# A change to a kernel

A Trainium2 kernel in raw Bass. Each change is traced through the code before it is run; then its result is given, and at the end why.

## The inputs

From the reference program:

~~~python
kernel_name = 'mk_xattn_ffn_d1_seqx_r4_75c39f'
~~~

The reference program's inputs, by name, type and shape:

~~~text
x: float32 [8, 256, 512]
ctx_2048: float32 [8, 256, 512]
L0_xattn_theta_w: float32 [128, 256]
L0_xattn_theta_b: float32 [128]
L0_xattn_phi_w: float32 [128, 256]
L0_xattn_phi_b: float32 [128]
L0_xattn_g_w: float32 [128, 256]
L0_xattn_g_b: float32 [128]
L0_xattn_ln_gamma: float32 [128, 512]
L0_xattn_ln_beta: float32 [128, 512]
L0_xattn_out_w: float32 [256, 128]
L0_xattn_out_b: float32 [256]
L0_ffn_gate_w: float32 [32, 512]
L0_ffn_w_gate: float32 [32, 512, 192]
L0_ffn_w_up: float32 [32, 512, 192]
L0_ffn_w_down: float32 [32, 192, 512]
~~~

## The kernel

This version passes the check below. Parts that the changes do not touch are left out, as marked.

~~~python
from contextlib import ExitStack
import concourse.bass as bass
from concourse import mybir
F32 = mybir.dt.float32
ALU = mybir.AluOpType
ACT = mybir.ActivationFunctionType
AX_X = mybir.AxisListType.X
P = 128
EPS = 1e-5
TOPK = 8
LOWEST = -3.0e38
F32R = mybir.dt.float32r
BF16 = mybir.dt.bfloat16
I32 = mybir.dt.int32
def build(nc, x, ctx2, theta_w, theta_b, phi_w, phi_b, g_w, g_b, gamma, beta, out_w, out_b,
          gate_w, w_gate, w_up, w_down, out):
    NB, D, T = x.shape
    L = theta_w.shape[0]
    E, H, I = w_gate.shape
    U = D // P
    NG = NB * U
    TC = T // P
    HC = H // P
    I2 = I - P
    VARH_AFTER = 2
    WARM, WARM_FIRST = 20, 28
    EARLY = 6
    EARLY_LAST = (5, 3)
    LATE = 6
    assert L == P and H == T
    TOK = NB * D
    REGION = P + TOK
    NT = TOK * TOPK // P + E
    RW = H + E + 1
    LEAST = TOK * TOPK // P
    NTX = NT + 4
    SPARE = E * REGION
    WCOLS = HC * 2 * I + 2 * H
    GU_END, DA_END = HC * 2 * I, HC * 2 * I + H
# ... lines 40 to 42 left out
    with ExitStack() as es:
        def sb(name, shape, dt=F32):
            return es.enter_context(nc.sbuf_tensor(name, shape, dt))
        def sem(name):
            return es.enter_context(nc.semaphore(name))
        bank = [es.enter_context(nc.psum_tensor(f"bank{i}", [P, 512], F32)) for i in range(8)]
        THETA, PHI, GPROJ, ATT = 4, 5, 6, 7
        OUTP = (PHI, THETA)
        x_all = sb("x_all", [P, NG, T])
        ctx_all = sb("ctx_all", [P, NG, T])
        xnTb = sb("xnTb", [P, U, HC, P])
        token_no = sb("token_no", [P, NG], I32)
        ident = sb("ident", [P, P])
# ... lines 56 to 80 left out
        raw_gate = probT[0:E, 3, :]
        last_rows = prob[:].rearrange("p a t -> p (a t)")[:, 0:U * RW].rearrange("p (u w) -> p u w", u=U)
        y_sb = ctx_all[:, 0:4, :]
        xg = ctx_all[:, 4:9, :].rearrange("p g t -> p (g t)")[:, 0:4 * RW].rearrange("p (s w) -> p s w", s=4)
        sil = probT[:, 0:2, 0:I]
        act = probT[:, 2:4, 0:I]
        bnO = sb("bnO", [P, 6])
# ... lines 88 to 96 left out
        row_f = hB[0:1, 0:NTX]
        is_first, is_middle, next_f = (hR[0:1, i * NTX:(i + 1) * NTX] for i in range(3))
# ... lines 99 to 139 left out
        n_turns = sb("n_turns", [1, 2], I32)
# ... lines 141 to 144 left out
        x_row = sb("x_row", [1, NTX], I32)
        expert_of = sb("expert_of", [1, NTX], I32)
        tile_needs = sb("tile_needs", [1, NTX, 2], I32)
        next_expert = sb("next_expert", [1, NTX], I32)
        to_split = sb("to_split", [1, NTX, 2], I32)
        first_tile = sb("first_tile", [1, NTX], I32)
        tile_token = sb("tile_token", [P, 4], I32)
        w_raw = sb("w_raw", [P, 2, WCOLS])
        w_hi = sb("w_hi", [P, 2, WCOLS], F32R)
        w_lo = sb("w_lo", [P, 2, WCOLS], F32R)
        xT_hi = sb("xT_hi", [P, 2, H], F32R)
        xT_lo = sb("xT_lo", [P, 2, H], F32R)
        aA_hi = sb("aA_hi", [P, 2, P], F32R)
        aA_lo = sb("aA_lo", [P, 2, P], F32R)
        aB = sb("aB", [P, 2, P], F32R)
        x_sorted = nc.dram_tensor("x_sorted", [SPARE + P, RW], F32, kind="Internal").ap()
# ... lines 161 to 171 left out
        gate_up_hi gate_up_ready down_hi down_ready xT_done xT_hi_ready xT_lo_ready gu_done sil_ready act_ready
        actT_done aT_hi_ready aT_lo_ready y_done y_evac dve_passed pool_passed act_passed sp_passed""".split()
        S = {n: sem(n) for n in names}
        xg_loaded = [sem(f"xg_loaded{i}") for i in range(4)]
        last_scattered = [sem(f"last_scattered{k}") for k in range(TOPK)]
        added = [sem(f"added{i}") for i in range(4)]
        block = es.enter_context(nc.Block())
        def is_last(b):
            return type(b) is int and b == NB - 1
        def wait(eng, name, value):
            if type(value) is not int or value > 0:
                eng.wait_ge(S[name], value)
        def wait_apart(eng, passed, *waits):
            for on, value in waits:
                if type(value) is not int or value > 0:
                    eng.wait_ge(on, value)
                    eng.sem_inc(S[passed], 1)
        def run_steps(eng, step):
            step(-1, False, False, False, True, True)
            step(0, False, False, True, True, True)
# ... lines 192 to 197 left out
            step(NB + 1, True, False, False, False, False)
        def run_tiles(eng, step):
            turns = load_turns(eng)
            for k in range(5):
                step(0, k, k > 0)
            with eng.Fori(1, NT // 4) as four:
                with eng.If(four < turns):
                    for k in range(1, 5):
                        step(four, k, True)
            return turns
        def quarter(four, k):
            return four + k // 4
        def is_before(four, k, first):
            return type(four) is int and 4 * four + k < first
        def load_turns(eng):
            return eng.value_load(n_turns[0:1, 0:1], min_val=LEAST // 4, max_val=NT // 4)
        def wait_added(eng, passed):
            eng.wait_ge(S["tables_ready"], 1)
            turns = load_turns(eng)
            wait_apart(eng, passed, *((added[i], 16 * turns) for i in range(4)))
        def split_cols(w, h, lo, hi):
            return w[:, bass.ds(h, 1), lo:hi].rearrange("p a (c h) -> p (a c) h", h=H)
        def load_split(eng, regs, j):
            found, e, h = regs
            eng.reg_load([found, h], to_split[0:1, bass.ds(j, 1), :].rearrange("p a b -> p (a b)"))
            eng.reg_alu(e, found, 0, ALU.max)
            return eng.snap(e, min_val=0, max_val=E - 1), eng.snap(h, min_val=0, max_val=1)
        def split_registers(eng, name):
            return [eng.alloc_register(f"{name}_{part}") for part in ("found", "expert", "half")]
        @block.sync
        def _(sp):
            def load_batch(b):
                sp.dma_start(x_all[:, bass.ds(U * b, U), :], x_v[:, bass.ds(U * b, U), :]).then_inc(S["batch_loaded"], 16)
                sp.dma_start(ctx_all[:, bass.ds(U * b, U), :], ctx_v[:, bass.ds(U * b, U), :]).then_inc(S["batch_loaded"], 16)
            def load_raw(e, s):
                gate_up = w_raw[:, s, 0:GU_END].rearrange("p (c i) -> p c i", c=HC)
                sp.dma_start(gate_up[:, :, 0:I], w_gate[bass.ds(e, 1), :, :].rearrange("a (c p) i -> p (a c) i", p=P)).then_inc(S["raw_loaded"], 16)
                sp.dma_start(gate_up[:, :, I:2 * I], w_up[bass.ds(e, 1), :, :].rearrange("a (c p) i -> p (a c) i", p=P)).then_inc(S["raw_loaded"], 16)
                sp.dma_start(w_raw[:, s, GU_END:DA_END], w_down[bass.ds(e, 1), 0:P, :].rearrange("a p h -> (a p) h")).then_inc(S["raw_loaded"], 16)
                for at in (0, I2):
                    sp.dma_start(w_raw[at:at + I2, s, DA_END:WCOLS], w_down[bass.ds(e, 1), P:I, :].rearrange("a p h -> (a p) h")).then_inc(S["raw_loaded"], 16)
            def store_rows(b):
                wait_apart(sp, "sp_passed", (S["x2_done"], U * b + U))
                sp.dma_start(out_v[:, bass.ds(U * b, U), :], x_all[:, bass.ds(U * b, U), :]).then_inc(S["rows_stored"], 16)
            load_batch(0)
            sp.wait_ge(S["batch_loaded"], 32)
            load_batch(1)
            load_raw(0, 0)
            sp.wait_ge(S["batch_loaded"], 64)
            load_batch(2)
            sp.wait_ge(S["raw_loaded"], 80)
            load_raw(1, 1)
            sp.wait_ge(S["batch_loaded"], 96)
            load_batch(3)
            sp.wait_ge(S["const_ready"], 7)
            sp.dma_start(x_sorted[0:SPARE, :].rearrange("(e r) h -> r e h", e=E)[0:P],
                         pad_rows[:].rearrange("p (a h) -> p a h", a=1).to_broadcast([P, E, RW])).then_inc(S["pad_zeroed"], 16)
            sp.dma_start(x_sorted[SPARE:SPARE + P, :], pad_rows[:]).then_inc(S["pad_zeroed"], 16)
            with sp.Fori(4, NB) as b:
                sp.wait_ge(S["batch_loaded"], 32 * b)
                sp.wait_ge(S["mv1_ready"], b)
                load_batch(b)
                store_rows(b - 4)
            with sp.Fori(NB - 4, NB) as b:
                store_rows(b)
            sp.dma_start(out[TOK:TOK + P, :], zero_rows).then_inc(S["rows_stored"], 16)
            for e in (2, 3):
                sp.wait_ge(S["gate_up_ready"], e - 1)
                sp.wait_ge(S["down_ready"], e - 1)
                sp.wait_ge(S["raw_loaded"], 80 * e)
                sp.wait_ge(S["xT_done"], 2 * e - 1)
                load_raw(e, e % 2)
            with sp.Fori(2, E // 2) as pair:
                for s in range(2):
                    wait_apart(sp, "sp_passed", (S["gate_up_ready"], 2 * pair + s - 1), (S["down_ready"], 2 * pair + s - 1), (S["raw_loaded"], 160 * pair + 80 * s))
                    load_raw(2 * pair + s, s)
            wait_added(sp, "sp_passed")
        @block.gpsimd
        def _(pool):
            pool.memset(ident[:], 0.0).then_inc(S["const_zero"], 1)
            pool.memset(mean_mat[:], 1.0 / P).then_inc(S["const_ready"], 1)
            pool.memset(eps[:], EPS).then_inc(S["const_ready"], 1)
# ... lines 280 to 282 left out
            pool.memset(ones_b[:], 1.0).then_inc(S["const_ready"], 1)
            pool.memset(neg_half[:], -0.5).then_inc(S["const_ready"], 1)
            pool.memset(mask_sum[:], 0.0).then_inc(S["const_ready"], 1)
            pool.memset(pad_rows[:], 0.0).then_inc(S["const_zero"], 1)
            pool.iota(token_no[:], [[P, NG]], base=0, channel_multiplier=1).then_inc(S["consts_i"], 1)
            pool.wait_ge(S["const_zero"], 2)
            pool.iota(pad_rows[:, RW - 1:RW].bitcast(I32), [[0, 1]], base=TOK, channel_multiplier=1).then_inc(S["const_ready"], 1)
            pool.iota(rowbase_i[:], [[REGION, E]], base=P, channel_multiplier=0).then_inc(S["consts_i"], 1)
            pool.iota(tile_no_i[:], [[1, NTX]], base=0, channel_multiplier=0).then_inc(S["consts_i"], 1)
            pool.wait_ge(S["const_ready"], 7)
            pool.wait_ge(S["consts_i"], 3)
# ... lines 294 to 313 left out
            def step(b, old, prev, cur, nxt, nxt2):
                if nxt and not cur:
                    pow_rstd(var1, rstd1, "rstd_ready", ("var1_ready", b + 2))
                if prev:
                    output_rstd(b)
                if old:
                    scatter(b - 2, 0, 0, EARLY)
                if nxt2 and prev:
                    pow_rstd(var12[:], rstd12[:], "rstd_ready", ("var1_ready", b + 3), ("var2_ready", b))
                elif nxt2:
                    pow_rstd(var1, rstd1, "rstd_ready", ("var1_ready", b + 3))
                elif prev:
                    pow_rstd(var2, rstd2, "rstd_ready", ("var2_ready", b))
                if old:
                    scatter(b - 2, 0, EARLY, TOPK)
                    scatter(b - 2, 1, 0, TOPK)
# ... lines 330 to 353 left out
            scatter(NB - 2, 0, EARLY_LAST[1], TOPK)
            wait_apart(pool, "pool_passed", (S["slots_ready1"], NB - 1), (S["xn2_kept1"], NB - 1))
            for k in reversed(range(LATE, TOPK)):
                scatter_column(xn2_kept, slots, 1, k, S["scattered1"])
            for k in reversed(range(TOPK)):
                if k < LATE:
                    scatter_column(xn2_kept, slots, 1, k, last_scattered[k])
                for u in range(U):
                    if k == TOPK - 1:
                        wait_apart(pool, "pool_passed", (S[f"slots_ready{u}"], NB), (S[f"xn2_kept{u}"], NB))
                    scatter_column(last_rows, last_slots, u, k, last_scattered[k])
            pool.wait_ge(S["tables_ready"], 1)
            pool.wait_ge(S["rows_stored"], 16 * (NB + 1))
            first_reg = pool.alloc_register("first")
            def add_tile(four, k):
                j, i = 4 * four + k, k % 4
                pool.reg_load(first_reg, first_tile[0:1, bass.ds(j, 1)])
                with pool.If(pool.snap(first_reg, min_val=0, max_val=1) > 0):
                    wait_apart(pool, "pool_passed", *((added[n], 16 * quarter(four, k) + 16 * (n < i)) for n in range(4)))
                wait_apart(pool, "pool_passed", (S["y_evac"], j + 1))
                pool.indirect_dma_start(out=out, out_offset=bass.IndirectOffsetOnAxis(ap=tile_token[:, i:i + 1], axis=0),
                                        in_=y_sb[:, i, :], in_offset=None, compute_op=ALU.add).then_inc(added[i], 16)
            def ffn(four, k, prev):
                if not is_before(four, k, 2):
                    add_tile(four, k - 2)
            run_tiles(pool, ffn)
            add_tile(pool.value_load(n_turns[0:1, 1:2], min_val=LEAST // 4 - 1, max_val=NT // 4 - 1), 3)
        @block.scalar
        def _(act_e):
            act_e.dma_start(raw_proj[:, 0, :], theta_w).then_inc(S["proj_loaded"], 16)
# ... lines 384 to 404 left out
            def step(b, old, prev, cur, nxt, nxt2):
                if cur:
                    if prev:
                        act_e.wait_ge(S["pt_done"], TC * b)
                    for t in range(TC):
                        act_e.wait_ge(S["rowmax_ready"], TC * b + t + 1)
                        act_e.activation(prob[:, t, :], bank[t][:], ACT.Exp, bias=nmax[:, t:t + 1],
                                         accum_out=esum[:, t:t + 1]).then_inc(S["exp_ready"], 1)
                if nxt:
                    if cur:
                        act_e.wait_ge(S["scores_done"], TC * b + TC)
                    act_e.wait_ge(S["phi_done"], b + 2)
                    act_e.activation(phX[:], bank[PHI][:], ACT.Identity, bias=ph_b[:]).then_inc(S["phi_ready"], 1)
                if cur:
                    act_e.wait_ge(S["erec_ready"], b + 1)
                    for t in range(TC):
                        m = act_e.activation(prob[:, t, :], prob[:, t, :], ACT.Copy, scale=erec[:, t:t + 1])
                    m.then_inc(S["pn_ready"], 1)
                if prev:
                    act_e.wait_ge(S["hB_ready"], b)
                    wait(act_e, "outp_done", U * b - U)
                    act_e.activation(hR[:], hB[:], ACT.Relu).then_inc(S["h_ready"], 1)
                if nxt:
                    evac_theta(b + 1)
                if old:
                    keep_rows(b - 2, 1)
                if cur:
                    if prev:
                        act_e.wait_ge(S["pv_done"], b)
                    for s in range(TC):
                        act_e.wait_ge(S["pt_done"], TC * b + s + 1)
                        act_e.activation(probT[:, s, :], bank[s % 2][:], ACT.Copy).then_inc(S["pt_copied"], 1)
                if prev:
                    for u in range(U):
                        act_e.wait_ge(S["xnT_done"], U * b - U + u + 1)
                        wait(act_e, "logits_done", U * b - U)
                        act_e.activation(xnTb[:, u, :, :], bank[2 + u][:].rearrange("p (c t) -> p c t", c=HC), ACT.Copy).then_inc(S["xnT_ready"], 1)
                    act_e.wait_ge(S["zl_ready"], b)
                    act_e.wait_ge(S["xn2_ready"], U * b)
                    wait(act_e, "slots_ready1", b - 1)
                    act_e.activation(ez[:], zl[:], ACT.Exp).then_inc(S["ez_ready"], 1)
                    keep_rows(b - 1, 0)
            run_steps(act_e, step)
            act_e.activation(act_table[:, 1:2], eps[:], ACT.Silu)
            def split_down_hi(e, h):
                wait_apart(act_e, "act_passed", (S["raw_loaded"], 80 * (e + 1)))
                act_e.activation(split_cols(w_hi, h, GU_END, WCOLS), split_cols(w_raw, h, GU_END, WCOLS), ACT.Copy).then_inc(S["down_hi"], 1)
            def split_gate_up_hi(e, h):
                wait_apart(act_e, "act_passed", (S["raw_loaded"], 80 * (e + 1)))
                act_e.activation(split_cols(w_hi, h, 0, GU_END), split_cols(w_raw, h, 0, GU_END), ACT.Copy).then_inc(S["gate_up_hi"], 1)
            for e in range(2):
                split_down_hi(e, e)
            act_e.wait_ge(S["rows_ready"], 1)
            for u in range(U):
                act_e.wait_ge(S[f"scattered{u}"], 16 * (TOPK * (NB - 1) - LATE * u))
            split_reg, next_split_reg = split_registers(act_e, "split"), split_registers(act_e, "next_split")
            row_reg = act_e.alloc_register("x_row")
            def load_tile(four, k):
                i = k % 4
                if is_before(four, k, TOPK):
                    act_e.wait_ge(last_scattered[TOPK - 1 - k], 16 * (U + (TOPK - 1 - k < LATE)))
                act_e.reg_load(row_reg, x_row[0:1, bass.ds(4 * four + k, 1)])
                row = act_e.snap(row_reg, min_val=0, max_val=SPARE)
                act_e.dma_start(xg[:, i, :], x_sorted[bass.ds(row, P), :]).then_inc(xg_loaded[i], 16)
            def xT_hi_part(j, s):
                act_e.wait_ge(S["xT_done"], j + 1)
                act_e.activation(xT_hi[:, s, :], bank[s][:], ACT.Copy).then_inc(S["xT_hi_ready"], 1)
            def ffn(four, k, prev):
                j = 4 * four + k
                s, o = k % 2, 1 - k % 2
                if prev:
                    act_e.wait_ge(S["actT_done"], j)
                    act_e.activation(aA_hi[:, o, :], bank[4 + o][:, 0:P], ACT.Copy)
                    act_e.activation(aB[0:I2, o, :], bank[4 + o][0:I2, P:2 * P], ACT.Copy).then_inc(S["aT_hi_ready"], 1)
                    e, h = load_split(act_e, split_reg, j - 1)
                    with act_e.If(e > 0):
                        split_down_hi(e, h)
                    e, h = load_split(act_e, next_split_reg, j)
                    with act_e.If(e > 0):
                        split_gate_up_hi(e, h)
                act_e.wait_ge(S["gu_done"], j + 1)
                act_e.activation(sil[:, s, :], bank[2 + s][:, 0:I], ACT.Silu).then_inc(S["sil_ready"], 1)
                xT_hi_part(j + 1, o)
                load_tile(four, k + 3)
                if prev:
                    act_e.wait_ge(S["y_done"], j)
                    if not is_before(four, k, 5):
                        act_e.wait_ge(added[(k - 1) % 4], 16 * quarter(four, k - 1))
                    act_e.activation(y_sb[:, (k - 1) % 4, :], bank[6 + o][:], ACT.Copy).then_inc(S["y_evac"], 1)
            load_tile(0, 0)
            xT_hi_part(0, 0)
            for k in (1, 2):
                load_tile(0, k)
            act_e.wait_ge(S["tables_ready"], 1)
            turns = run_tiles(act_e, ffn)
            wait_apart(act_e, "act_passed", (xg_loaded[2], 16 * turns + 16), (xg_loaded[3], 16 * turns + 16))
        @block.vector
        def _(dve):
            def keep_weights():
                for k in range(3):
                    dve.wait_ge(S["wT_done"], k + 1)
                    dve.tensor_copy(projT[:, k, :, :], bank[k][:, 0:U * L].rearrange("p (u l) -> p u l", u=U)).then_inc(S["wT_ready"], 1)
                dve.wait_ge(S["wT_done"], 5)
                dve.tensor_copy(outT[:], bank[3][:, 0:D]).then_inc(S["wT_ready"], 1)
                dve.tensor_copy(gateT[:], bank[4][:, 0:HC * E].rearrange("p (c e) -> p c e", c=HC)).then_inc(S["wT_ready"], 1)
                dve.wait_ge(S["consts_f"], 4)
# ... lines 511 to 700 left out
            dve.tensor_scalar(x_row[:], row_f, float(SPARE), None, ALU.min).then_inc(S["rows_ready"], 1)
            dve.tensor_scalar(is_middle, owner, 1.0, None, ALU.is_ge).then_inc(S["split_found"], 1)
            dve.tensor_scalar(is_first, tile_in, 0.0, None, ALU.is_equal).then_inc(S["split_found"], 1)
            dve.wait_ge(S["split_found"], 2)
            dve.scalar_tensor_tensor(first_tile[:], owner, float(E), is_first, ALU.is_ge, ALU.max)
            dve.tensor_tensor(is_first, is_first, is_middle, ALU.mult).then_inc(S["split_found"], 1)
            dve.wait_ge(S["split_found"], 3)
            dve.tensor_scalar(is_middle, owner, float(E - 1), None, ALU.is_lt).then_inc(S["split_found"], 1)
            dve.wait_ge(S["split_found"], 4)
            dve.tensor_tensor(is_first, is_first, is_middle, ALU.mult).then_inc(S["split_found"], 1)
            dve.wait_ge(S["split_found"], 5)
            dve.scalar_tensor_tensor(next_f, owner, 1.0, is_first, ALU.add, ALU.mult).then_inc(S["split_found"], 1)
            dve.wait_ge(S["split_found"], 6)
            dve.tensor_copy(next_expert[:], next_f).then_inc(S["split_found"], 1)
            dve.tensor_copy(to_split[:, :, 0], next_f)
            dve.wait_ge(S["split_found"], 7)
            dve.tensor_scalar(to_split[:, :, 1], next_expert[:], 1, None, ALU.bitwise_and).then_inc(S["tables_ready"], 1)
            def xT_lo_part(j, s):
                dve.wait_ge(S["xT_hi_ready"], j + 1)
                dve.tensor_tensor(xT_lo[:, s, :], bank[s][:], xT_hi[:, s, :].bitcast(F32), ALU.subtract).then_inc(S["xT_lo_ready"], 1)
            def split_down_lo(e, h):
                wait_apart(dve, "dve_passed", (S["down_hi"], e + 1))
                dve.tensor_tensor(split_cols(w_lo, h, GU_END, WCOLS), split_cols(w_raw, h, GU_END, WCOLS),
                                  split_cols(w_hi, h, GU_END, WCOLS).bitcast(F32), ALU.subtract).then_inc(S["down_ready"], 1)
            def split_gate_up_lo(e, h):
                wait_apart(dve, "dve_passed", (S["gate_up_hi"], e + 1))
                dve.tensor_tensor(split_cols(w_lo, h, 0, GU_END), split_cols(w_raw, h, 0, GU_END),
                                  split_cols(w_hi, h, 0, GU_END).bitcast(F32), ALU.subtract).then_inc(S["gate_up_ready"], 1)
            for e in range(2):
                split_down_lo(e, e)
            split_reg, next_split_reg = split_registers(dve, "split"), split_registers(dve, "next_split")
            expert_reg = dve.alloc_register("expert")
            def ffn(four, k, prev):
                j = 4 * four + k
                i, s, o = k % 4, k % 2, 1 - k % 2
                dve.reg_load(expert_reg, expert_of[0:1, bass.ds(j, 1)])
                e = dve.snap(expert_reg, min_val=0, max_val=E - 1)
                if prev:
                    dve.wait_ge(S["aT_hi_ready"], j)
                    dve.tensor_tensor(aA_lo[:, o, :], bank[4 + o][:, 0:P], aA_hi[:, o, :].bitcast(F32), ALU.subtract)
                    dve.tensor_tensor(aB[I2:2 * I2, o, :], bank[4 + o][0:I2, P:2 * P], aB[0:I2, o, :].bitcast(F32), ALU.subtract).then_inc(S["aT_lo_ready"], 1)
                if not is_before(four, k, 2):
                    split_e, split_h = load_split(dve, split_reg, j - 2)
                    with dve.If(split_e > 0):
                        split_down_lo(split_e, split_h)
                if prev:
                    split_e, split_h = load_split(dve, next_split_reg, j - 1)
                    with dve.If(split_e > 0):
                        split_gate_up_lo(split_e, split_h)
                if not is_before(four, k, 4):
                    dve.wait_ge(added[i], 16 * quarter(four, k))
                dve.tensor_copy(tile_token[:, i:i + 1], xg[:, i, RW - 1:RW].bitcast(I32))
                dve.wait_ge(S["sil_ready"], j + 1)
                dve.scalar_tensor_tensor(act[:, s, :], sil[:, s, :], xg[:, i, bass.ds(H + e, 1)], bank[2 + s][:, I:2 * I],
                                         ALU.mult, ALU.mult).then_inc(S["act_ready"], 1)
                xT_lo_part(j + 1, o)
            xT_lo_part(0, 0)
            run_tiles(dve, ffn)
        @block.tensor
        def _(pe):
            pe.wait_ge(S["const_ready"], 7)
            for _ in range(12):
# ... lines 763 to 778 left out
            def keep_clock(n):
                for _ in range(n):
                    pe.matmul(bank[GPROJ][:, T // 2:T], w_hi[:, 0, 0:P], w_hi[:, 0, 0:T // 2], start=True, stop=True)
# ... lines 782 to 886 left out
            run_steps(pe, step)
            pe.wait_ge(S["mask_sum_ready"], NB)
            pe.matmul(bank[1][0:E, 0:1], mask_sum[:], ones_b[:, 0:1], start=True, stop=True).then_inc(S["count_done"], 1)
            pe.wait_ge(S["n_tile_ready"], 1)
            pe.matmul(bank[2][0:E, 0:1], tri_incl[:], n_tile[:], start=True, stop=True)
            pe.matmul(bank[3][0:1, 0:E], n_tile[:], tri_incl[:], start=True, stop=True).then_inc(S["cum_done"], 1)
            pe.wait_ge(S["past_ready"], 3)
            pe.wait_ge(S["key0_ready"], NB)
            pe.matmul(bank[4][0:1, 0:NTX], ones_b[0:E, 0:1], past[:], start=True, stop=True)
            pe.matmul(bank[5][0:1, 0:NTX], n_tile[:], past[:], start=True, stop=True)
            pe.matmul(bank[7][0:1, 0:NTX], n_pad[:], owned[:], start=True, stop=True).then_inc(S["owner_done"], 1)
            keep_clock(WARM_FIRST)
            pe.wait_ge(S["rows_ready"], 1)
            half_reg = [pe.alloc_register("half0"), pe.alloc_register("half1")]
            experts_reg = [pe.alloc_register("experts0"), pe.alloc_register("experts1")]
            found_reg = pe.alloc_register("experts_found")
            def transpose_x(four, k):
                i = k % 4
                pe.wait_ge(xg_loaded[i], 16 * quarter(four, k) + 16)
                for c in range(HC):
                    m = pe.transpose(bank[i % 2][:, c * P:(c + 1) * P], xg[:, i, c * P:(c + 1) * P], ident[:])
                m.then_inc(S["xT_done"], 1)
            def ffn(four, k, prev):
                j = 4 * four + k
                s, o = k % 2, 1 - k % 2
                pe.reg_load([found_reg, half_reg[s]], tile_needs[0:1, bass.ds(j, 1), :].rearrange("p a b -> p (a b)"))
                pe.reg_alu(experts_reg[s], found_reg, 1, ALU.max)
                experts = pe.snap(experts_reg[s], min_val=1, max_val=E)
                h = pe.snap(half_reg[s], min_val=0, max_val=1)
                if prev:
                    experts_prev = pe.snap(experts_reg[o], min_val=1, max_val=E)
                    h_prev = pe.snap(half_reg[o], min_val=0, max_val=1)
                done = j if type(j) is int else pe.snap(j)
                begun = j + 1 if type(j) is int else pe.snap(j + 1)
                if prev:
                    pe.wait_ge(S["act_ready"], done)
                    pe.transpose(bank[4 + o][:, 0:P], act[:, o, 0:P], ident[:])
                    pe.transpose(bank[4 + o][0:I2, P:2 * P], act[:, o, P:I], ident[:]).then_inc(S["actT_done"], 1)
                pe.wait_ge(S["gate_up_ready"], experts)
                pe.wait_ge(S["xT_hi_ready"], begun)
                out_gu = bank[2 + s][:, 0:2 * I]
                def gate_up(w, c):
                    return w[:, bass.ds(h, 1), c * 2 * I:(c + 1) * 2 * I].rearrange("p a i -> p (a i)")
                for c in range(HC):
                    pe.matmul(out_gu, xT_hi[:, s, c * P:(c + 1) * P], gate_up(w_hi, c), start=(c == 0), stop=False)
                    pe.matmul(out_gu, xT_hi[:, s, c * P:(c + 1) * P], gate_up(w_lo, c), start=False, stop=False)
                pe.wait_ge(S["xT_lo_ready"], begun)
                for c in range(HC):
                    m = pe.matmul(out_gu, xT_lo[:, s, c * P:(c + 1) * P], gate_up(w_hi, c), start=False, stop=(c == HC - 1))
                m.then_inc(S["gu_done"], 1)
                transpose_x(four, k + 1)
                if prev:
                    pe.wait_ge(S["down_ready"], experts_prev)
                    pe.wait_ge(S["aT_lo_ready"], done)
                    if not is_before(four, k, 3):
                        pe.wait_ge(S["y_evac"], j - 2)
                    def down(w, rows, lo, hi):
                        return w[0:rows, bass.ds(h_prev, 1), lo:hi].rearrange("p a i -> p (a i)")
                    out_y = bank[6 + o][:]
                    pe.matmul(out_y, aA_hi[:, o, :], down(w_hi, P, GU_END, DA_END), start=True, stop=False)
                    pe.matmul(out_y, aA_hi[:, o, :], down(w_lo, P, GU_END, DA_END), start=False, stop=False)
                    pe.matmul(out_y, aB[:, o, :], down(w_lo, P, DA_END, WCOLS), start=False, stop=False)
                    pe.matmul(out_y, aA_lo[:, o, :], down(w_hi, P, GU_END, DA_END), start=False, stop=False)
                    pe.matmul(out_y, aB[:, o, :], down(w_hi, P, DA_END, WCOLS), start=False, stop=True).then_inc(S["y_done"], 1)
            transpose_x(0, 0)
            run_tiles(pe, ffn)
_INS = ['x', 'ctx_2048', 'L0_xattn_theta_w', 'L0_xattn_theta_b', 'L0_xattn_phi_w', 'L0_xattn_phi_b', 'L0_xattn_g_w', 'L0_xattn_g_b',
        'L0_xattn_ln_gamma', 'L0_xattn_ln_beta', 'L0_xattn_out_w', 'L0_xattn_out_b', 'L0_ffn_gate_w', 'L0_ffn_w_gate', 'L0_ffn_w_up',
        'L0_ffn_w_down']
_TOKENS, _H = 8 * 256, 512
_OUTS = [((_TOKENS + P, _H), 'float32')]
def kernel(**inputs):
# ... lines 959 to 964 left out
    for name in _INS:
        a = _np.ascontiguousarray(inputs[name])
        arrays[f"in_{name}_dram"] = a
        args.append(nc.dram_tensor(f"in_{name}_dram", a.shape, _mybir.dt.from_np(a.dtype), kind="ExternalInput").ap())
    for i, (shape, dtype) in enumerate(_OUTS):
        dt = _mybir.dt.from_np(_np.dtype(dtype))
        args.append(nc.dram_tensor(f"out_{i}_dram", shape, dt, kind="ExternalOutput").ap())
# ... lines 972 to 976 left out
~~~

## The check

Each version is built for the chip and then run in the instruction-level simulator with its race detector on. The run must end, and the outputs must be finite and agree with the reference within bounds. A version can fail by a data race, a semaphore race, a deadlock, NaN or inf, wrong values, a read of memory that it has not written, or a refusal by the build. The simulator fills memory that was never written with NaN and refuses most reads of bytes that still belong to an earlier tile.

## Change 1, to the kernel above

~~~diff
--- before.py
+++ after.py
@@ -33,7 +33,9 @@
     NT = TOK * TOPK // P + E
     RW = H + E + 1
     LEAST = TOK * TOPK // P
-    NTX = NT + 4
+    AHEAD = 5
+    SLOTS = 8
+    NTX = NT + SLOTS
     SPARE = E * REGION
     WCOLS = HC * 2 * I + 2 * H
     GU_END, DA_END = HC * 2 * I, HC * 2 * I + H
@@ -81,7 +83,7 @@
         raw_gate = probT[0:E, 3, :]
         last_rows = prob[:].rearrange("p a t -> p (a t)")[:, 0:U * RW].rearrange("p (u w) -> p u w", u=U)
         y_sb = ctx_all[:, 0:4, :]
-        xg = ctx_all[:, 4:9, :].rearrange("p g t -> p (g t)")[:, 0:4 * RW].rearrange("p (s w) -> p s w", s=4)
+        xg = x_all[:, 0:9, :].rearrange("p g t -> p (g t)")[:, 0:SLOTS * RW].rearrange("p (s w) -> p s w", s=SLOTS)
         sil = probT[:, 0:2, 0:I]
         act = probT[:, 2:4, 0:I]
         bnO = sb("bnO", [P, 6])
@@ -146,9 +148,10 @@
         expert_of = sb("expert_of", [1, NTX], I32)
         tile_needs = sb("tile_needs", [1, NTX, 2], I32)
         next_expert = sb("next_expert", [1, NTX], I32)
-        to_split = sb("to_split", [1, NTX, 2], I32)
+        act_needs = sb("act_needs", [1, NTX, 3], I32)
+        dve_needs = sb("dve_needs", [1, NTX, 3], I32)
         first_tile = sb("first_tile", [1, NTX], I32)
-        tile_token = sb("tile_token", [P, 4], I32)
+        tile_token = sb("tile_token", [P, SLOTS], I32)
         w_raw = sb("w_raw", [P, 2, WCOLS])
         w_hi = sb("w_hi", [P, 2, WCOLS], F32R)
         w_lo = sb("w_lo", [P, 2, WCOLS], F32R)
@@ -172,7 +175,7 @@
         gate_up_hi gate_up_ready down_hi down_ready xT_done xT_hi_ready xT_lo_ready gu_done sil_ready act_ready
         actT_done aT_hi_ready aT_lo_ready y_done y_evac dve_passed pool_passed act_passed sp_passed""".split()
         S = {n: sem(n) for n in names}
-        xg_loaded = [sem(f"xg_loaded{i}") for i in range(4)]
+        xg_loaded = [sem(f"xg_loaded{i}") for i in range(SLOTS)]
         last_scattered = [sem(f"last_scattered{k}") for k in range(TOPK)]
         added = [sem(f"added{i}") for i in range(4)]
         block = es.enter_context(nc.Block())
@@ -198,32 +201,36 @@
             step(NB + 1, True, False, False, False, False)
         def run_tiles(eng, step):
             turns = load_turns(eng)
-            for k in range(5):
-                step(0, k, k > 0)
-            with eng.Fori(1, NT // 4) as four:
-                with eng.If(four < turns):
-                    for k in range(1, 5):
-                        step(four, k, True)
+            for k in range(SLOTS):
+                step(0, k)
+            with eng.Fori(1, NT // SLOTS) as eight:
+                with eng.If(2 * eight < turns):
+                    for k in range(4):
+                        step(eight, k)
+                with eng.If(2 * eight + 1 < turns):
+                    for k in range(4, SLOTS):
+                        step(eight, k)
             return turns
-        def quarter(four, k):
-            return four + k // 4
-        def is_before(four, k, first):
-            return type(four) is int and 4 * four + k < first
+        def quarter(eight, k):
+            return 2 * eight + k // 4
+        def is_before(eight, k, first):
+            return type(eight) is int and SLOTS * eight + k < first
         def load_turns(eng):
             return eng.value_load(n_turns[0:1, 0:1], min_val=LEAST // 4, max_val=NT // 4)
+        def load_last_turn(eng):
+            return eng.value_load(n_turns[0:1, 1:2], min_val=LEAST // 4 - 1, max_val=NT // 4 - 1)
         def wait_added(eng, passed):
             eng.wait_ge(S["tables_ready"], 1)
             turns = load_turns(eng)
             wait_apart(eng, passed, *((added[i], 16 * turns) for i in range(4)))
         def split_cols(w, h, lo, hi):
             return w[:, bass.ds(h, 1), lo:hi].rearrange("p a (c h) -> p (a c) h", h=H)
-        def load_split(eng, regs, j):
+        def split_at(eng, regs):
             found, e, h = regs
-            eng.reg_load([found, h], to_split[0:1, bass.ds(j, 1), :].rearrange("p a b -> p (a b)"))
             eng.reg_alu(e, found, 0, ALU.max)
             return eng.snap(e, min_val=0, max_val=E - 1), eng.snap(h, min_val=0, max_val=1)
-        def split_registers(eng, name):
-            return [eng.alloc_register(f"{name}_{part}") for part in ("found", "expert", "half")]
+        def split_registers(eng):
+            return [[eng.alloc_register(f"split_{part}{s}") for part in ("found", "expert", "half")] for s in range(2)]
         @block.sync
         def _(sp):
             def load_batch(b):
@@ -283,6 +290,7 @@
             pool.memset(ones_b[:], 1.0).then_inc(S["const_ready"], 1)
             pool.memset(neg_half[:], -0.5).then_inc(S["const_ready"], 1)
             pool.memset(mask_sum[:], 0.0).then_inc(S["const_ready"], 1)
+            pool.memset(dve_needs[:, 0:1, :], 0)
             pool.memset(pad_rows[:], 0.0).then_inc(S["const_zero"], 1)
             pool.iota(token_no[:], [[P, NG]], base=0, channel_multiplier=1).then_inc(S["consts_i"], 1)
             pool.wait_ge(S["const_zero"], 2)
@@ -365,19 +373,15 @@
             pool.wait_ge(S["tables_ready"], 1)
             pool.wait_ge(S["rows_stored"], 16 * (NB + 1))
             first_reg = pool.alloc_register("first")
-            def add_tile(four, k):
-                j, i = 4 * four + k, k % 4
+            def add_tile(eight, k):
+                j, i = SLOTS * eight + k, k % 4
                 pool.reg_load(first_reg, first_tile[0:1, bass.ds(j, 1)])
                 with pool.If(pool.snap(first_reg, min_val=0, max_val=1) > 0):
-                    wait_apart(pool, "pool_passed", *((added[n], 16 * quarter(four, k) + 16 * (n < i)) for n in range(4)))
+                    wait_apart(pool, "pool_passed", *((added[n], 16 * quarter(eight, k) + 16 * (n < i)) for n in range(4)))
                 wait_apart(pool, "pool_passed", (S["y_evac"], j + 1))
-                pool.indirect_dma_start(out=out, out_offset=bass.IndirectOffsetOnAxis(ap=tile_token[:, i:i + 1], axis=0),
+                pool.indirect_dma_start(out=out, out_offset=bass.IndirectOffsetOnAxis(ap=tile_token[:, k:k + 1], axis=0),
                                         in_=y_sb[:, i, :], in_offset=None, compute_op=ALU.add).then_inc(added[i], 16)
-            def ffn(four, k, prev):
-                if not is_before(four, k, 2):
-                    add_tile(four, k - 2)
-            run_tiles(pool, ffn)
-            add_tile(pool.value_load(n_turns[0:1, 1:2], min_val=LEAST // 4 - 1, max_val=NT // 4 - 1), 3)
+            run_tiles(pool, add_tile)
         @block.scalar
         def _(act_e):
             act_e.dma_start(raw_proj[:, 0, :], theta_w).then_inc(S["proj_loaded"], 16)
@@ -455,49 +459,60 @@
             for e in range(2):
                 split_down_hi(e, e)
             act_e.wait_ge(S["rows_ready"], 1)
+            act_e.wait_ge(S["rows_stored"], 16 * (NB + 1))
             for u in range(U):
                 act_e.wait_ge(S[f"scattered{u}"], 16 * (TOPK * (NB - 1) - LATE * u))
-            split_reg, next_split_reg = split_registers(act_e, "split"), split_registers(act_e, "next_split")
+            split_reg = split_registers(act_e)
             row_reg = act_e.alloc_register("x_row")
-            def load_tile(four, k):
-                i = k % 4
-                if is_before(four, k, TOPK):
+            def load_tile(eight, k, row_reg):
+                n, i = divmod(k, SLOTS)
+                if is_before(eight, k, TOPK):
                     act_e.wait_ge(last_scattered[TOPK - 1 - k], 16 * (U + (TOPK - 1 - k < LATE)))
-                act_e.reg_load(row_reg, x_row[0:1, bass.ds(4 * four + k, 1)])
                 row = act_e.snap(row_reg, min_val=0, max_val=SPARE)
                 act_e.dma_start(xg[:, i, :], x_sorted[bass.ds(row, P), :]).then_inc(xg_loaded[i], 16)
             def xT_hi_part(j, s):
                 act_e.wait_ge(S["xT_done"], j + 1)
                 act_e.activation(xT_hi[:, s, :], bank[s][:], ACT.Copy).then_inc(S["xT_hi_ready"], 1)
-            def ffn(four, k, prev):
-                j = 4 * four + k
+            def split_act_hi(j, o):
+                act_e.wait_ge(S["actT_done"], j + 1)
+                act_e.activation(aA_hi[:, o, :], bank[4 + o][:, 0:P], ACT.Copy)
+                act_e.activation(aB[0:I2, o, :], bank[4 + o][0:I2, P:2 * P], ACT.Copy).then_inc(S["aT_hi_ready"], 1)
+            def evac_y(j, i, used):
+                act_e.wait_ge(S["y_done"], j + 1)
+                if used is not None:
+                    act_e.wait_ge(added[i], used)
+                act_e.activation(y_sb[:, i, :], bank[6 + i % 2][:], ACT.Copy).then_inc(S["y_evac"], 1)
+            def ffn(eight, k):
+                j = SLOTS * eight + k
                 s, o = k % 2, 1 - k % 2
-                if prev:
-                    act_e.wait_ge(S["actT_done"], j)
-                    act_e.activation(aA_hi[:, o, :], bank[4 + o][:, 0:P], ACT.Copy)
-                    act_e.activation(aB[0:I2, o, :], bank[4 + o][0:I2, P:2 * P], ACT.Copy).then_inc(S["aT_hi_ready"], 1)
-                    e, h = load_split(act_e, split_reg, j - 1)
+                act_e.reg_load([row_reg, split_reg[s][0], split_reg[s][2]], act_needs[0:1, bass.ds(j, 1), :].rearrange("p a b -> p (a b)"))
+                act_e.wait_ge(S["gu_done"], j + 1)
+                act_e.activation(sil[:, s, :], bank[2 + s][:, 0:I], ACT.Silu).then_inc(S["sil_ready"], 1)
+                xT_hi_part(j + 2, s)
+                load_tile(eight, k + AHEAD, row_reg)
+                if not is_before(eight, k, 1):
+                    split_act_hi(j - 1, o)
+                if not is_before(eight, k, 2):
+                    evac_y(j - 2, (k - 2) % 4, None if is_before(eight, k, 6) else 16 * quarter(eight, k - 6) + 16)
+                if not is_before(eight, k, 1):
+                    e, h = split_at(act_e, split_reg[o])
                     with act_e.If(e > 0):
                         split_down_hi(e, h)
-                    e, h = load_split(act_e, next_split_reg, j)
-                    with act_e.If(e > 0):
-                        split_gate_up_hi(e, h)
-                act_e.wait_ge(S["gu_done"], j + 1)
-                act_e.activation(sil[:, s, :], bank[2 + s][:, 0:I], ACT.Silu).then_inc(S["sil_ready"], 1)
-                xT_hi_part(j + 1, o)
-                load_tile(four, k + 3)
-                if prev:
-                    act_e.wait_ge(S["y_done"], j)
-                    if not is_before(four, k, 5):
-                        act_e.wait_ge(added[(k - 1) % 4], 16 * quarter(four, k - 1))
-                    act_e.activation(y_sb[:, (k - 1) % 4, :], bank[6 + o][:], ACT.Copy).then_inc(S["y_evac"], 1)
-            load_tile(0, 0)
-            xT_hi_part(0, 0)
-            for k in (1, 2):
-                load_tile(0, k)
+                e, h = split_at(act_e, split_reg[s])
+                with act_e.If(e > 0):
+                    split_gate_up_hi(e, h)
+            for k in range(AHEAD):
+                act_e.reg_load(row_reg, x_row[0:1, k:k + 1])
+                load_tile(0, k, row_reg)
+                if k < 2:
+                    xT_hi_part(k, k)
             act_e.wait_ge(S["tables_ready"], 1)
-            turns = run_tiles(act_e, ffn)
-            wait_apart(act_e, "act_passed", (xg_loaded[2], 16 * turns + 16), (xg_loaded[3], 16 * turns + 16))
+            run_tiles(act_e, ffn)
+            last = load_last_turn(act_e)
+            split_act_hi(4 * last + 3, 1)
+            evac_y(4 * last + 2, 2, 16 * last)
+            evac_y(4 * last + 3, 3, 16 * last)
+            wait_apart(act_e, "act_passed", *((xg_loaded[i], 16 * ((4 * last + 3 + AHEAD + SLOTS - i) // SLOTS)) for i in range(SLOTS)))
         @block.vector
         def _(dve):
             def keep_weights():
@@ -712,9 +727,13 @@
             dve.scalar_tensor_tensor(next_f, owner, 1.0, is_first, ALU.add, ALU.mult).then_inc(S["split_found"], 1)
             dve.wait_ge(S["split_found"], 6)
             dve.tensor_copy(next_expert[:], next_f).then_inc(S["split_found"], 1)
-            dve.tensor_copy(to_split[:, :, 0], next_f)
+            dve.tensor_copy(act_needs[:, :, 1], next_f)
+            dve.tensor_copy(dve_needs[:, 1:NTX, 1], next_f[:, 0:NTX - 1])
+            dve.tensor_copy(dve_needs[:, :, 0], expert_of[:])
+            dve.tensor_scalar(act_needs[:, 0:NTX - AHEAD, 0], row_f[:, AHEAD:NTX], float(SPARE), None, ALU.min)
             dve.wait_ge(S["split_found"], 7)
-            dve.tensor_scalar(to_split[:, :, 1], next_expert[:], 1, None, ALU.bitwise_and).then_inc(S["tables_ready"], 1)
+            dve.tensor_scalar(dve_needs[:, 1:NTX, 2], next_expert[:, 0:NTX - 1], 1, None, ALU.bitwise_and)
+            dve.tensor_scalar(act_needs[:, :, 2], next_expert[:], 1, None, ALU.bitwise_and).then_inc(S["tables_ready"], 1)
             def xT_lo_part(j, s):
                 dve.wait_ge(S["xT_hi_ready"], j + 1)
                 dve.tensor_tensor(xT_lo[:, s, :], bank[s][:], xT_hi[:, s, :].bitcast(F32), ALU.subtract).then_inc(S["xT_lo_ready"], 1)
@@ -728,34 +747,38 @@
                                   split_cols(w_hi, h, 0, GU_END).bitcast(F32), ALU.subtract).then_inc(S["gate_up_ready"], 1)
             for e in range(2):
                 split_down_lo(e, e)
-            split_reg, next_split_reg = split_registers(dve, "split"), split_registers(dve, "next_split")
+            split_reg = split_registers(dve)
             expert_reg = dve.alloc_register("expert")
-            def ffn(four, k, prev):
-                j = 4 * four + k
-                i, s, o = k % 4, k % 2, 1 - k % 2
-                dve.reg_load(expert_reg, expert_of[0:1, bass.ds(j, 1)])
+            def split_act_lo(j, o):
+                dve.wait_ge(S["aT_hi_ready"], j + 1)
+                dve.tensor_tensor(aA_lo[:, o, :], bank[4 + o][:, 0:P], aA_hi[:, o, :].bitcast(F32), ALU.subtract)
+                dve.tensor_tensor(aB[I2:2 * I2, o, :], bank[4 + o][0:I2, P:2 * P], aB[0:I2, o, :].bitcast(F32), ALU.subtract).then_inc(S["aT_lo_ready"], 1)
+            def ffn(eight, k):
+                j = SLOTS * eight + k
+                s, o = k % 2, 1 - k % 2
+                dve.reg_load([expert_reg, split_reg[o][0], split_reg[o][2]], dve_needs[0:1, bass.ds(j, 1), :].rearrange("p a b -> p (a b)"))
                 e = dve.snap(expert_reg, min_val=0, max_val=E - 1)
-                if prev:
-                    dve.wait_ge(S["aT_hi_ready"], j)
-                    dve.tensor_tensor(aA_lo[:, o, :], bank[4 + o][:, 0:P], aA_hi[:, o, :].bitcast(F32), ALU.subtract)
-                    dve.tensor_tensor(aB[I2:2 * I2, o, :], bank[4 + o][0:I2, P:2 * P], aB[0:I2, o, :].bitcast(F32), ALU.subtract).then_inc(S["aT_lo_ready"], 1)
-                if not is_before(four, k, 2):
-                    split_e, split_h = load_split(dve, split_reg, j - 2)
+                if not is_before(eight, k, 1):
+                    split_e, split_h = split_at(dve, split_reg[s])
                     with dve.If(split_e > 0):
                         split_down_lo(split_e, split_h)
-                if prev:
-                    split_e, split_h = load_split(dve, next_split_reg, j - 1)
-                    with dve.If(split_e > 0):
-                        split_gate_up_lo(split_e, split_h)
-                if not is_before(four, k, 4):
-                    dve.wait_ge(added[i], 16 * quarter(four, k))
-                dve.tensor_copy(tile_token[:, i:i + 1], xg[:, i, RW - 1:RW].bitcast(I32))
+                split_e, split_h = split_at(dve, split_reg[o])
+                with dve.If(split_e > 0):
+                    split_gate_up_lo(split_e, split_h)
+                if not is_before(eight, k, SLOTS):
+                    dve.wait_ge(added[k % 4], 16 * (quarter(eight, k) - 1))
+                dve.tensor_copy(tile_token[:, k:k + 1], xg[:, k, RW - 1:RW].bitcast(I32))
                 dve.wait_ge(S["sil_ready"], j + 1)
-                dve.scalar_tensor_tensor(act[:, s, :], sil[:, s, :], xg[:, i, bass.ds(H + e, 1)], bank[2 + s][:, I:2 * I],
+                dve.scalar_tensor_tensor(act[:, s, :], sil[:, s, :], xg[:, k, bass.ds(H + e, 1)], bank[2 + s][:, I:2 * I],
                                          ALU.mult, ALU.mult).then_inc(S["act_ready"], 1)
-                xT_lo_part(j + 1, o)
+                xT_lo_part(j + 2, s)
+                if not is_before(eight, k, 1):
+                    split_act_lo(j - 1, o)
             xT_lo_part(0, 0)
+            xT_lo_part(1, 1)
+            dve.wait_ge(S["tables_ready"], 1)
             run_tiles(dve, ffn)
+            split_act_lo(4 * load_last_turn(dve) + 3, 1)
         @block.tensor
         def _(pe):
             pe.wait_ge(S["const_ready"], 7)
@@ -897,31 +920,43 @@
             pe.matmul(bank[7][0:1, 0:NTX], n_pad[:], owned[:], start=True, stop=True).then_inc(S["owner_done"], 1)
             keep_clock(WARM_FIRST)
             pe.wait_ge(S["rows_ready"], 1)
-            half_reg = [pe.alloc_register("half0"), pe.alloc_register("half1")]
-            experts_reg = [pe.alloc_register("experts0"), pe.alloc_register("experts1")]
+            half_reg = [pe.alloc_register(f"half{i}") for i in range(4)]
+            experts_reg = [pe.alloc_register(f"experts{i}") for i in range(4)]
             found_reg = pe.alloc_register("experts_found")
-            def transpose_x(four, k):
-                i = k % 4
-                pe.wait_ge(xg_loaded[i], 16 * quarter(four, k) + 16)
+            def transpose_x(eight, k):
+                n, i = divmod(k, SLOTS)
+                pe.wait_ge(xg_loaded[i], 16 * (eight + n) + 16)
                 for c in range(HC):
                     m = pe.transpose(bank[i % 2][:, c * P:(c + 1) * P], xg[:, i, c * P:(c + 1) * P], ident[:])
                 m.then_inc(S["xT_done"], 1)
-            def ffn(four, k, prev):
-                j = 4 * four + k
-                s, o = k % 2, 1 - k % 2
-                pe.reg_load([found_reg, half_reg[s]], tile_needs[0:1, bass.ds(j, 1), :].rearrange("p a b -> p (a b)"))
-                pe.reg_alu(experts_reg[s], found_reg, 1, ALU.max)
-                experts = pe.snap(experts_reg[s], min_val=1, max_val=E)
-                h = pe.snap(half_reg[s], min_val=0, max_val=1)
-                if prev:
-                    experts_prev = pe.snap(experts_reg[o], min_val=1, max_val=E)
-                    h_prev = pe.snap(half_reg[o], min_val=0, max_val=1)
-                done = j if type(j) is int else pe.snap(j)
+            def transpose_act(j, o):
+                pe.wait_ge(S["act_ready"], j + 1)
+                pe.transpose(bank[4 + o][:, 0:P], act[:, o, 0:P], ident[:])
+                pe.transpose(bank[4 + o][0:I2, P:2 * P], act[:, o, P:I], ident[:]).then_inc(S["actT_done"], 1)
+            def down(j, i, first):
+                s = i % 2
+                experts = pe.snap(experts_reg[i], min_val=1, max_val=E)
+                h = pe.snap(half_reg[i], min_val=0, max_val=1)
+                pe.wait_ge(S["down_ready"], experts)
+                pe.wait_ge(S["aT_lo_ready"], j + 1)
+                if not first:
+                    pe.wait_ge(S["y_evac"], j - 1)
+                def part(w, lo, hi):
+                    return w[:, bass.ds(h, 1), lo:hi].rearrange("p a i -> p (a i)")
+                out_y = bank[6 + s][:]
+                pe.matmul(out_y, aA_hi[:, s, :], part(w_hi, GU_END, DA_END), start=True, stop=False)
+                pe.matmul(out_y, aA_hi[:, s, :], part(w_lo, GU_END, DA_END), start=False, stop=False)
+                pe.matmul(out_y, aB[:, s, :], part(w_lo, DA_END, WCOLS), start=False, stop=False)
+                pe.matmul(out_y, aA_lo[:, s, :], part(w_hi, GU_END, DA_END), start=False, stop=False)
+                pe.matmul(out_y, aB[:, s, :], part(w_hi, DA_END, WCOLS), start=False, stop=True).then_inc(S["y_done"], 1)
+            def ffn(eight, k):
+                j = SLOTS * eight + k
+                s, o, i = k % 2, 1 - k % 2, k % 4
+                pe.reg_load([found_reg, half_reg[i]], tile_needs[0:1, bass.ds(j, 1), :].rearrange("p a b -> p (a b)"))
+                pe.reg_alu(experts_reg[i], found_reg, 1, ALU.max)
+                experts = pe.snap(experts_reg[i], min_val=1, max_val=E)
+                h = pe.snap(half_reg[i], min_val=0, max_val=1)
                 begun = j + 1 if type(j) is int else pe.snap(j + 1)
-                if prev:
-                    pe.wait_ge(S["act_ready"], done)
-                    pe.transpose(bank[4 + o][:, 0:P], act[:, o, 0:P], ident[:])
-                    pe.transpose(bank[4 + o][0:I2, P:2 * P], act[:, o, P:I], ident[:]).then_inc(S["actT_done"], 1)
                 pe.wait_ge(S["gate_up_ready"], experts)
                 pe.wait_ge(S["xT_hi_ready"], begun)
                 out_gu = bank[2 + s][:, 0:2 * I]
@@ -934,22 +969,18 @@
                 for c in range(HC):
                     m = pe.matmul(out_gu, xT_lo[:, s, c * P:(c + 1) * P], gate_up(w_hi, c), start=False, stop=(c == HC - 1))
                 m.then_inc(S["gu_done"], 1)
-                transpose_x(four, k + 1)
-                if prev:
-                    pe.wait_ge(S["down_ready"], experts_prev)
-                    pe.wait_ge(S["aT_lo_ready"], done)
-                    if not is_before(four, k, 3):
-                        pe.wait_ge(S["y_evac"], j - 2)
-                    def down(w, rows, lo, hi):
-                        return w[0:rows, bass.ds(h_prev, 1), lo:hi].rearrange("p a i -> p (a i)")
-                    out_y = bank[6 + o][:]
-                    pe.matmul(out_y, aA_hi[:, o, :], down(w_hi, P, GU_END, DA_END), start=True, stop=False)
-                    pe.matmul(out_y, aA_hi[:, o, :], down(w_lo, P, GU_END, DA_END), start=False, stop=False)
-                    pe.matmul(out_y, aB[:, o, :], down(w_lo, P, DA_END, WCOLS), start=False, stop=False)
-                    pe.matmul(out_y, aA_lo[:, o, :], down(w_hi, P, GU_END, DA_END), start=False, stop=False)
-                    pe.matmul(out_y, aB[:, o, :], down(w_hi, P, DA_END, WCOLS), start=False, stop=True).then_inc(S["y_done"], 1)
+                transpose_x(eight, k + 2)
+                if not is_before(eight, k, 1):
+                    transpose_act(j - 1, o)
+                if not is_before(eight, k, 2):
+                    down(j - 2, (k - 2) % 4, is_before(eight, k, 4))
             transpose_x(0, 0)
+            transpose_x(0, 1)
             run_tiles(pe, ffn)
+            last = load_last_turn(pe)
+            transpose_act(4 * last + 3, 1)
+            down(4 * last + 2, 2, False)
+            down(4 * last + 3, 3, False)
 _INS = ['x', 'ctx_2048', 'L0_xattn_theta_w', 'L0_xattn_theta_b', 'L0_xattn_phi_w', 'L0_xattn_phi_b', 'L0_xattn_g_w', 'L0_xattn_g_b',
         'L0_xattn_ln_gamma', 'L0_xattn_ln_beta', 'L0_xattn_out_w', 'L0_xattn_out_b', 'L0_ffn_gate_w', 'L0_ffn_w_gate', 'L0_ffn_w_up',
         'L0_ffn_w_down']
~~~

### Trace

1. The diff, hunk by hunk.
- Constants: `AHEAD = 5`, `SLOTS = 8`, `NTX = NT + SLOTS`, so the tables grow by four columns.
- `xg` moves from `ctx_all` groups 4 to 8 to `x_all` groups 0 to 8, with eight slots.
- `to_split` gives way to `act_needs` and `dve_needs` (three columns each); `tile_token` has eight columns; `xg_loaded` has eight semaphores.
- `run_tiles` has eight static tiles, then `Fori(1, NT // SLOTS)` with two guarded halves; `quarter`, `is_before`, `split_at` and `load_last_turn` follow.
- Pool: a memset of `dve_needs[:, 0:1, :]`; `add_tile` runs in step.
- ACT: waits on `rows_stored`, loads five tiles ahead, splits weights after evacuation, new tail.
- DVE: new table writes, xT_lo two ahead, `split_act_lo` after the product, new tail.
- PE: four register pairs, transposes two ahead, down projection two tiles late, new tail.

2. Does the `xg` view fit, and is `x_all` free? The slots need 8*(512+E+1) floats out of 9*512 = 4608, which fits for E up to 63. With E = 16 the need is 4232. SP stores `x_all` under `rows_stored`; ACT executes `act_e.wait_ge(S["rows_stored"], 16 * (NB + 1))`, which is the full total of 8 row stores and one `zero_rows` store, so no partial count can meet it. Earlier compute readers of the last batch precede `xn2_kept`, the scatters and `last_scattered[7]`, which tile 0 awaits. Normalisation bodies are left out and are not guessed at. SP reaches those stores with no wait on the later ACT code, so no cycle arises here.

3. Loop bounds. NT = 128 + E. For E = 16, NT = 144, the most turns is 36, and `eight` runs 1 to 17; 2*17+1 = 35 is the last quarter. The smallest turn count is 32, so the static eight tiles always exist. For odd `turns` the second guard skips, and `last = turns - 1` (bounds of `n_turns[0:1, 1:2]`) names the right quarter. For other E that is a multiple of 8 the halves also cover everything.

4. Are all table entries written before being read? `act_needs[:, 0:NTX - AHEAD, 0]` leaves the last five entries unwritten. ACT reads j up to NT-1 = NTX-9, below NTX-5. `dve_needs` at j = 0 gets zeros from Pool and the expert from DVE; columns 1 and 2 start at j = 1. Is Pool's memset ordered with DVE's later write of column 0? The memset precedes `pad_rows` and the final iota into `const_ready`; PE waits for 7 of those, and DVE waits for PE's `wT_done`. Both Pool instructions touch partition 0, so the same core does them in order. `expert_of` and `row_f` were produced before `split_found` steps whose waits DVE has passed; `next_expert` is covered by `split_found` 7. The last write increments `tables_ready`, and DVE now waits for it as ACT does. The longest `hR` use is 3*152 = 456 columns for E = 16.

5. Register rotation. DVE tile j loads the split of j-1 into `split_reg[o]`; tile j+1 sees that same set as `split_reg[s]`. So gate_up_lo uses next[j-1] and down_lo next[j-2], the old pairing. At j = 0 the entry is zero and `If(split_e > 0)` skips. ACT loads next[j] into `[s]` and uses `[o]` for next[j-1]. PE keeps four sets, and `(k - 2) % 4` reads the set loaded two tiles ago, also across k = 7 to 0.

6. Can the weight split overwrite weights in use? `next_f` is owner+1 at the first tile of an owner f from 1 to E-2. At tile j (first of f), gate_up_hi(f+1) overwrites the half of f-1, last used by tile j-1; ACT has waited `gu_done` j+1. Then down_hi(f+1) fires at tile j+1, and the last down projection of f-1 is tile j-1. ACT tile j+1 first runs `evac_y(j-1)`, waiting `y_done` j. The DVE lo halves wait on `gate_up_hi` and `down_hi`, so they inherit this order.

7. `xg` slots: ACT tile j loads j+5 into the slot of j-3. Last readers of that slot are the transposes and DVE's product and token copy at j-3. ACT waited `gu_done` j+1, which PE gives after `xT_lo_ready` j+1, which DVE gives at the end of tile j-2. The reuse is ordered. The PE wait for tile 9 at eight = 0 is slot 1, 16*(0+1)+16 = 32, its second load. Tiles 0 to 7 still take their own `last_scattered` waits: 0 to 4 in the preload, 5 to 7 at k = 0 to 2.

8. PSUM banks.
- Banks 0/1: PE writes tile j+2 after `xT_lo_ready` j+1, so ACT and DVE have both read tile j.
- Banks 2/3: PE gate_up j follows `transpose_act(j-2)`, which waited `act_ready` j-1, so DVE's read of the up half is complete.
- Banks 4/5: `transpose_act(j-1)` follows `down(j-3)`, which waited `aT_lo_ready` j-2. ACT rewriting `aA_hi` waits `actT_done` j; the Trainium skill's tensor engine page states that matmuls complete in program order, so `down(j-3)` has finished reading.
- Banks 6/7: `down` waits `y_evac` j-1 in its own numbering, i.e. the tile two earlier is out. Its skip at k < 4 covers tiles 0 and 1.
`sil` reuse follows from the xT_lo chain of step 7; `xT_hi` and `xT_lo` reuse both follow `gu_done`.

9. `y_sb` and `tile_token`. At eight = 1, k = 0, tile 6 is evacuated to slot 2; the wait is 16*(2 + (-6)//4) + 16 = 16, tile 2's add. At eight = 0, k = 6, tile 4 waits 16*0+16 for tile 0. DVE at tile 8 waits `added[0]` at 16*(2-1) = 16, tile 0's add, before rewriting column 0. Two adds on one `added[i]` never overlap, because the second needs the evacuation that waited for the first, so no partial count of 16 is mixed.

10. Is there a cycle? PE tile j needs xT at j (made at tile j-2 by ACT and DVE), `act_ready` j (DVE tile j-1) and `aT_lo_ready` j-1 (end of DVE tile j-1). DVE tile j-1 needs ACT tile j-2's splits and `sil_ready` j, then xT_hi of j+1 and `aT_hi_ready` j-1 from ACT tile j-1. That last one needs PE tile j-1's `transpose_act(j-2)`, whose input DVE made at tile j-2. Everything points backward. `down(j-2)` needs down_ready of its expert, split by DVE no later than tile j-1. SP's reload for expert 3 waits `xT_done` 5, met at PE tile 2.

11. Tail. PE transposes tile 4last+3, then down for 4last+2 and 4last+3. ACT makes `split_act_hi(4last+3)` first, then two evacuations with `16 * last`, the add one quarter back. DVE finishes `split_act_lo`. The last load is tile 4last+8, so slot i has (4last+16-i)//8 loads, as the final wait says. That wait uses `//` on a register value, and `reg_load` takes three registers; both are extensions of printed forms, and no line forbids either. The index 4last+8 is at most NT+4, inside `NTX`.

12. Weighing. No fault is found. The riskiest new access is the DMA of tile j+5 over `xg` slot (j+5)%8, now inside `x_all`; it is closed by `act_e.wait_ge(S["gu_done"], j + 1)` with the xT_lo chain, and at the start by the `rows_stored` wait. What remains is unseen lines that use `NTX` or read `x_all`, and the builder's handling of the new expressions. The forecast is a pass.

Verdict before the run: it passes the check (chance of passing: 77 in 100).

### Result

The version passed the check. It also gave the right result on a Trainium2 chip.

## Why change 1 passed

A near version failed with a data race:

~~~text
RaceCondition: Single-core race (core 0)
READ(dve_needs) without proper synchronization with prior op WRITE(dve_needs) which is DVE instruction #456, but this READ is only synchronized with DVE instructions through #453.
Prior Instruction I-3337 : DVE TensorCopy out=[dt.int32@dve_needs_set:[[504, 1], [3, 168]]] in=[dt.int32@expert_of_set:[[168, 1], [1, 168]]] 
Current Instruction I-3361 : DVE TensorLoad out=[R[DVE_expert], R[DVE_split_found1], R[DVE_split_half1]] in=[dt.int32@dve_needs_set:[[504, 1], [1, 3]]] 
~~~

From that version to this one:

~~~diff
--- before.py
+++ after.py
@@ -218,4 +218,6 @@
         def load_turns(eng):
             return eng.value_load(n_turns[0:1, 0:1], min_val=LEAST // 4, max_val=NT // 4)
+        def load_last_turn(eng):
+            return eng.value_load(n_turns[0:1, 1:2], min_val=LEAST // 4 - 1, max_val=NT // 4 - 1)
         def wait_added(eng, passed):
             eng.wait_ge(S["tables_ready"], 1)
@@ -506,9 +508,10 @@
                     xT_hi_part(k, k)
             act_e.wait_ge(S["tables_ready"], 1)
-            turns = run_tiles(act_e, ffn)
-            split_act_hi(4 * turns - 1, 1)
-            evac_y(4 * turns - 2, 2, 16 * turns - 16)
-            evac_y(4 * turns - 1, 3, 16 * turns - 16)
-            wait_apart(act_e, "act_passed", *((xg_loaded[i], 16 * ((4 * turns + AHEAD - 1 - i) // SLOTS) + 16) for i in range(SLOTS)))
+            run_tiles(act_e, ffn)
+            last = load_last_turn(act_e)
+            split_act_hi(4 * last + 3, 1)
+            evac_y(4 * last + 2, 2, 16 * last)
+            evac_y(4 * last + 3, 3, 16 * last)
+            wait_apart(act_e, "act_passed", *((xg_loaded[i], 16 * ((4 * last + 3 + AHEAD + SLOTS - i) // SLOTS)) for i in range(SLOTS)))
         @block.vector
         def _(dve):
@@ -774,6 +777,7 @@
             xT_lo_part(0, 0)
             xT_lo_part(1, 1)
-            turns = run_tiles(dve, ffn)
-            split_act_lo(4 * turns - 1, 1)
+            dve.wait_ge(S["tables_ready"], 1)
+            run_tiles(dve, ffn)
+            split_act_lo(4 * load_last_turn(dve) + 3, 1)
         @block.tensor
         def _(pe):
@@ -973,8 +977,9 @@
             transpose_x(0, 0)
             transpose_x(0, 1)
-            turns = run_tiles(pe, ffn)
-            transpose_act(4 * turns - 1, 1)
-            down(4 * turns - 2, 2, False)
-            down(4 * turns - 1, 3, False)
+            run_tiles(pe, ffn)
+            last = load_last_turn(pe)
+            transpose_act(4 * last + 3, 1)
+            down(4 * last + 2, 2, False)
+            down(4 * last + 3, 3, False)
 _INS = ['x', 'ctx_2048', 'L0_xattn_theta_w', 'L0_xattn_theta_b', 'L0_xattn_phi_w', 'L0_xattn_phi_b', 'L0_xattn_g_w', 'L0_xattn_g_b',
         'L0_xattn_ln_gamma', 'L0_xattn_ln_beta', 'L0_xattn_out_w', 'L0_xattn_out_b', 'L0_ffn_gate_w', 'L0_ffn_w_gate', 'L0_ffn_w_up',
~~~

The new table `dve_needs` is written by DVE and then read by DVE's own `reg_load` in `ffn`. Sharing the engine does not order the two. The PSUM page of the Trainium skill states that the sequencer waits only for prior instructions to be dispatched, not to complete. The simulator enforces the same rule.

The near version went from `xT_lo_part(1, 1)` straight to `turns = run_tiles(dve, ffn)`. Its message names the pair: I-3337, the TensorCopy `dve_needs[:, :, 0]` from `expert_of` (#456), and I-3361, the three-register load of tile 0, synchronised only through #453. The earlier waits did not cover the table writes. `dve.wait_ge(S["tables_ready"], 1)` does: the final `act_needs` bitwise instruction increments it after all `dve_needs` writes, and the Trainium skill calls VectorE's queue strict FIFO.

Before the change, tile 0 read `expert_of`, whose writer and wait are left out. DVE first read `to_split` at tile 1, after tile 0's `dve.wait_ge(S["sil_ready"], j + 1)`. ACT gives `sil_ready` only after its own `tables_ready` wait, so that read was ordered indirectly. Moving the first table read to tile 0 removed that cover. What the near version would do on a chip: not run.

The trace in hindsight. The forecast was right. Step 4 decided it, with "DVE now waits for it as ACT does", though it did not spell out that a register load can overtake DVE's own writes, and the last step ranked the `xg` reload as riskier. The sums in steps 2, 3 and 4 rested on a guessed E = 16. The message's row of 168 entries gives NTX = 168, NT = 160, E = 32: the slots need 4360 of 4608 floats, turns reach 40, `eight` runs 1 to 19, and three rows take 504 columns. The conclusions stand. Step 2 left the normalisation bodies open. The pass settles step 11's doubts about `//` on a register value and a three-register `reg_load`.

To carry over. When a change moves an engine's first register load of a table ahead of the wait that indirectly covered it, check for an explicit wait on the table's last write, even when the same engine wrote it.
